# A change to a kernel

A Trainium2 kernel in raw Bass. Each change is traced through the code before it is run; then its result is given, and at the end why.

## The inputs

From the reference program:

~~~python
kernel_name = 'mk_sandwich_d2_jaxref_r8_7ec8b8'
~~~

The reference program's inputs, by name, type and shape:

~~~text
L0_attn_x: float32 [16, 256, 128]
L0_attn_in_proj_w: float32 [128, 512]
L0_attn_conv_w: float32 [256, 4]
L0_attn_conv_b: float32 [256]
L0_attn_x_proj_w: float32 [256, 40]
L0_attn_dt_proj_w: float32 [8, 256]
L0_attn_dt_proj_b: float32 [256]
L0_attn_A_log: float32 [256, 16]
L0_attn_D_param: float32 [256]
L0_attn_out_proj_w: float32 [256, 128]
L0_ffn_wq: float32 [128, 128]
L0_ffn_bq: float32 [128]
L0_ffn_wk: float32 [128, 128]
L0_ffn_bk: float32 [128]
L0_ffn_wv: float32 [128, 128]
L0_ffn_bv: float32 [128]
L0_ffn_wo: float32 [128, 128]
L0_ffn_bo: float32 [128]
L0_ffn_ln1_g: float32 [128]
L0_ffn_ln1_b: float32 [128]
L0_ffn_ln2_g: float32 [128]
L0_ffn_ln2_b: float32 [128]
L0_ffn_wr: float32 [128, 8]
L0_ffn_w1: float32 [8, 128, 512]
L0_ffn_b1: float32 [8, 512]
L0_ffn_w2: float32 [8, 512, 128]
L0_ffn_b2: float32 [8, 128]
L1_attn_W_qkv: float32 [128, 384]
L1_attn_b_qkv: float32 [384]
L1_attn_W_out: float32 [128, 128]
L1_attn_b_out: float32 [128]
L1_ffn_wqkv: float32 [2, 128, 1536]
L1_ffn_q_scale: float32 [2, 64]
L1_ffn_k_scale: float32 [2, 64]
L1_ffn_wo: float32 [2, 512, 128]
L1_ffn_ln_g: float32 [2, 128]
L1_ffn_ln_b: float32 [2, 128]
L1_ffn_w1: float32 [2, 128, 682]
L1_ffn_b1: float32 [2, 682]
L1_ffn_w2: float32 [2, 341, 128]
L1_ffn_b2: float32 [2, 128]
~~~

## The kernel

This version passes the check below. Parts that the changes do not touch are left out, as marked.

~~~python
from contextlib import ExitStack
import numpy as np
import concourse.bass as bass
from concourse import mybir
F32 = mybir.dt.float32
BF16 = mybir.dt.bfloat16
ALU = mybir.AluOpType
ACT = mybir.ActivationFunctionType
AX = mybir.AxisListType
P = 128
NB, T, C = 16, 256, 128
NTOK = NB * T
EPS = 1e-5
def at_least(eng, sem, value):
    if not isinstance(value, int) or value > 0:
        eng.wait_ge(sem, value)
# ... lines 17 to 126 left out
def layout_local(a):
# ... lines 128 to 141 left out
    for n in range(2):
# ... lines 143 to 146 left out
        b1 = np.zeros((2, 384), np.float32)
# ... lines 148 to 162 left out
def phase_mamba(nc, w, x_dram, x1_dram):
    NG, GT, NCH, SQ = 8, 512, 4, 2
# ... lines 165 to 168 left out
    with ExitStack() as ctx:
        m = Arena(nc, ctx, "m")
        ident = m.sb("ident", [P, P])
# ... lines 172 to 233 left out
        with nc.Block() as block:
# ... lines 235 to 290 left out
            def _(pe):
# ... lines 292 to 314 left out
                def project(g, p):
                    pe.wait_ge(u_sb, 4 * g + 3)
                    for h in range(H):
                        last = pe.matmul(pr[1][0:104, :], xp_w[:, h, :], u[p][:, h, :], start=(h == 0), stop=(h == 1))
                    last.then_inc(bc_mm, 1)
# ... lines 320 to 402 left out
            def _(act):
# ... lines 404 to 406 left out
                def copy_xT(g):
# ... lines 408 to 410 left out
                    nc.scalar.copy(xnT[:, :, KC - 1:], pool_view).then_inc(xT_sb, 1)
                def silu(g, p, j):
# ... lines 413 to 416 left out
                    if j < 2:
                        nc.scalar.activation(u[p][:, j, :], bank, ACT.Silu, bias=conv_b[:, j:j + 1]).then_inc(u_sb, 1)
# ... lines 419 to 422 left out
                def bc_high(g, p):
                    act.wait_ge(bc_mm, g + 1)
                    at_least(act, cc_mm, NS * (g - 1))
                    nc.scalar.copy(bc[p][:, :], pr[1][0:96, :]).then_inc(bc_hi, 1)
                    at_least(act, dt_mm, 2 * g)
                    nc.scalar.copy(dtr[96:104, :], pr[1][96:104, :]).then_inc(bc_hi, 1)
                def softplus(g, p):
# ... lines 430 to 437 left out
                    nc.scalar.activation(lnp[:, :, :], e_abs[:, :, :], ACT.Ln, bias=1.0).then_inc(ln_sb, 1)
                def b_copy(g, p, s):
# ... lines 440 to 442 left out
                    nc.scalar.copy(bsb[s % 4][:, :], b_ps[s % 2][:, :]).then_inc(b_sb, 1)
# ... lines 444 to 488 left out
            def _(dve):
# ... lines 490 to 530 left out
                def step_size(g, p, h):
                    dve.wait_ge(ln_sb, g + 1)
                    flat = dt[p][:, h, :, :].rearrange("p q t -> p (q t)")
                    if h == 0:
                        at_least(dve, da_rd, 2 * NS * (g - 1))
                    pre_own.mark(dve.tensor_scalar(flat, pr[h][:, :], dt_b[:, h:h + 1], 0.0, ALU.add, ALU.max))
                    pre_own.settle()
                    dve.tensor_tensor(flat, flat, lnp[:, h, :], ALU.add).then_inc(dt_rd, 1)
# ... lines 539 to 621 left out
                gate(NG - 1, 1)
                post_stats(NG - 1)
                post_add(NG - 1, 1, 16 * (NG // 2 - 1))
        m.clear_semaphores()
# ... lines 626 to 632 stand in the diff
        wq, wk = m.sb("wq", [P, G, P]), m.sb("wk", [P, G, P])
        bq, bk = m.sb("bq", [P, G]), m.sb("bk", [P, G])
        wv, wo = m.sb("wv", [P, C]), m.sb("wo", [P, C])
        bv, bo = m.sb("bv", [P, C]), m.sb("bo", [P, C])
        wr = m.sb("wr", [P, 8])
        g1, b1, g2, b2 = (m.sb(n, [P, 1]) for n in ("g1", "b1", "g2", "b2"))
# ... lines 639 to 643 left out
        hn = m.sb("hn", [P, NCH, C])
        hT = m.sb("hT", [P, T])
        qT = [m.sb(f"qT{i}", [P, G, T]) for i in range(2)]
        kT = [m.sb(f"kT{i}", [P, G, T]) for i in range(2)]
        v = [m.sb(f"v{i}", [P, NCH, NH, HP]) for i in range(2)]
        mpad = m.sb("mpad", [P, NCH, G, P])
        pt = [m.sb(f"pt{i}", [P, J, T]) for i in range(2)]
        oT = m.sb("oT", [P, G, T])
        rsum = m.sb("rsum", [P, NCH, NH])
        o = m.sb("o", [P, NCH, NH, HD])
        oT2 = m.sb("oT2", [P, T])
# ... lines 655 to 659 left out
        h2T = [m.sb(f"h2T{i}", [P, T]) for i in range(2)]
        logit = m.sb("logit", [P, NB * NCH, 8])
        s1 = m.ps("s1", (P, J, T))
        s2 = m.ps("s2", (P, J, T))
        o_ps = m.ps("o_ps", (P, G, T))
        ms = m.ps("ms", (P, G, T))
        half = [ms[:, 2 * i:2 * i + 2, :] for i in range(2)]
        flat = [h.rearrange("p a t -> p (a t)") for h in half]
        w_in, scaled, w_ready = m.sem("w_in"), m.sem("scaled"), m.sem("w_ready")
        x_in = [m.sem(f"x_in{i}") for i in range(PIECES)]
        ln_step, out_step = m.sem("ln_step"), m.sem("out_step")
        var_rd, rstd_rd, var2_rd, rstd2_rd = m.sem("var_rd"), m.sem("rstd_rd"), m.sem("var2_rd"), m.sem("rstd2_rd")
        hn_rd, hT_mm, hT_sb = m.sem("hn_rd"), m.sem("hT_mm"), m.sem("hT_sb")
        q_mm, q_sb, k_mm, k_sb, v_mm, v_sb = (m.sem(n) for n in ("q_mm", "q_sb", "k_mm", "k_sb", "v_mm", "v_sb"))
        pair_mm = m.sem("pair_mm")
        s1_mm, max_rd, m_mm, m_sb = m.sem("s1_mm"), m.sem("max_rd"), m.sem("m_mm"), m.sem("m_sb")
        s2_mm, exp_rd, pv_mm, oT_sb = m.sem("s2_mm"), m.sem("exp_rd"), m.sem("pv_mm"), m.sem("oT_sb")
        oq_mm, o_rd, o2_mm, o2_sb, wo_mm, xa_rd = (m.sem(n) for n in ("oq_mm", "o_rd", "o2_mm", "o2_sb", "wo_mm", "xa_rd"))
        var3_rd, rstd3_rd, h2_rd, h2_mm, h2_sb = (m.sem(n) for n in ("var3_rd", "rstd3_rd", "h2_rd", "h2_mm", "h2_sb"))
        lg_mm, lg_rd = m.sem("lg_mm"), m.sem("lg_rd")
# ... lines 680 to 683 left out
        with nc.Block() as block:
            @block.sync
            def _(sp):
                n = NB * NCH // PIECES
                xv = x1_dram.rearrange("(i c p) n -> i p c n", c=n, p=P)
                sp.dma_start(xn[:, 0:n, :], xv[0]).then_inc(x_in[0], 16)
                loads = ((ident, "ident"), (wq, "wq_pad"), (wk, "wk_pad"), (bq, "bq_pad"), (bk, "bk_pad"),
                         (wv, "L0_ffn_wv"), (wo, "L0_ffn_wo"), (bv, "bv_row"), (bo, "bo_row"), (wr, "L0_ffn_wr"),
                         (g1, "ln1_g_col"), (b1, "ln1_b_col"), (g2, "ln2_g_col"), (b2, "ln2_b_col"))
                for dst, name in loads:
                    sp.dma_start(dst[:], w[name]).then_inc(w_in, 16)
                for i in range(1, PIECES):
                    sp.dma_start(xn[:, i * n:(i + 1) * n, :], xv[i]).then_inc(x_in[i], 16)
                def store(b, p):
                    sp.wait_ge(xa_rd, b + 1)
                    sp.dma_start(xav[b], xa[p][:, :, :]).then_inc(xa_out[p], 16)
                    sp.wait_ge(h2_sb, b + 1)
                    sp.dma_start(h2T_dram[:, bass.ds(b * T, T)], h2T[p][:, :]).then_inc(h2_out[p], 16)
# ... lines 702 to 704 left out
                sp.wait_ge(lg_rd, NB)
# ... lines 706 to 711 left out
            def _(pool):
# ... lines 713 to 716 left out
                def norm_in(b):
                    power(ve, rstd, var_rd, rstd_rd, b)
                    power(ve2, rstd2, var2_rd, rstd2_rd, b)
                def norm_out(b):
                    power(ve3, rstd3, var3_rd, rstd3_rd, b)
                norm_in(0)
                norm_in(1)
                norm_in(2)
                with pool.Fori(0, NB - 3) as b:
                    norm_out(b)
                    norm_in(b + 3)
                for b in range(NB - 3, NB):
                    norm_out(b)
            @block.tensor
            def _(pe):
# ... lines 732 to 744 stand in the diff
                def keys(b):
                    pe.wait_ge(q_sb, G * (b + 1))
                    for g in range(G):
                        last = pe.matmul(ms[:, g, :], wk[:, g, :], hT[:, :], start=True, stop=True)
# ... lines 749 to 754 stand in the diff
                    last.then_inc(v_mm, 1)
                def s1_pair(p, t, js):
                    g, c = t // NCH, t % NCH
                    for j in js:
                        r = slice(HP * j, HP * j + HP)
                        last = pe.matmul(s1[:, j, :], qT[p][r, g, c * P:(c + 1) * P], kT[p][r, g, :], start=True, stop=True)
                    return last
                def s2_pair(p, t, js):
                    g, c = t // NCH, t % NCH
                    for j in js:
                        r = slice(HP * j, HP * j + HP)
                        last = pe.matmul(s2[:, j, :], kT[p][r, g, c * P:(c + 1) * P], qT[p][r, g, :], start=True, stop=True)
                    return last
                def wait_s1(b, t):
                    if t == 0:
                        pe.wait_ge(k_sb, b + 1)
                    at_least(pe, max_rd, 8 * b + t)
                def wait_s2(b, t):
                    if t % NCH == 0:
                        pe.wait_ge(m_sb, G * b + t // NCH + 1)
                    at_least(pe, exp_rd, 8 * b + t)
                def scores(b, p, t, b1, p1, t1, between):
                    wait_s2(b, t)
                    wait_s1(b1, t1)
# ... lines 779 to 781 left out
                    pe.wait_ge(pair_mm, LEAD + 8 * b + t + 1)
                    s1_pair(p1, t1, (1, 3)).then_inc(s1_mm, 1)
                    s2_pair(p, t, (0, 2)).then_inc(s2_mm, 1)
                def first_scores(t):
                    wait_s1(0, t)
                    s1_pair(0, t, (0, 2)).then_inc(pair_mm, 1)
                    pe.wait_ge(pair_mm, t + 1)
                    s1_pair(0, t, (1, 3)).then_inc(s1_mm, 1)
                def last_scores(b, p, t, between):
                    wait_s2(b, t)
                    s2_pair(p, t, (1, 3)).then_inc(pair_mm, 1)
                    between()
                    pe.wait_ge(pair_mm, LEAD + 8 * b + t + 1)
# ... lines 795 to 816 stand in the diff
                    last.then_inc(oq_mm, 1)
                def turn_out(b):
                    pe.wait_ge(o_rd, b + 1)
                    for c in range(NCH):
                        last = pe.transpose(flat[0][:, c * P:(c + 1) * P],
                                            o[:, c, :, :].rearrange("p h d -> p (h d)"), ident[:, :])
                    last.then_inc(o2_mm, 1)
                def project(b):
                    pe.wait_ge(o2_sb, b + 1)
                    for c in range(NCH):
                        last = pe.matmul(flat[1][:, c * P:(c + 1) * P], oT2[:, c * P:(c + 1) * P], wo[:, :],
                                         start=True, stop=True)
                    last.then_inc(wo_mm, 1)
                def h2_transposed(b):
                    pe.wait_ge(h2_rd, b + 1)
                    for c in range(NCH):
                        last = pe.transpose(flat[1][:, c * P:(c + 1) * P], h2n[:, c, :], ident[:, :])
                    last.then_inc(h2_mm, 1)
                def router(b, p):
                    pe.wait_ge(h2_sb, b + 1)
                    for c in range(NCH):
                        last = pe.matmul(flat[0][:, c * 8:(c + 1) * 8], h2T[p][:, c * P:(c + 1) * P], wr[:, :],
                                         start=True, stop=True)
                    last.then_inc(lg_mm, 1)
                def body(b, p, first=False, last=0):
                    q = 1 - p
                    for t in range(8):
                        def between():
                            if t > 0:
                                weigh(b, p, t - 1)
                            elif not first:
                                weigh(b - 1, q, 7)
                        if t < 8 - LEAD:
                            scores(b, p, t, b, p, t + LEAD, between)
                        elif last < 2:
# ... lines 852 to 902 stand in the diff
                    body(2 * k, 0)
                    body(2 * k + 1, 1)
                body(NB - 2, 0, last=1)
                body(NB - 1, 1, last=2)
                weigh(NB - 1, 1, 7)
                pe.wait_ge(lg_rd, NB - 1)
                turn_heads(NB - 1)
                turn_out(NB - 1)
                project(NB - 1)
                h2_transposed(NB - 1)
                router(NB - 1, 1)
            @block.scalar
            def _(act):
                act.wait_ge(w_ready, 1)
# ... lines 917 to 923 stand in the diff
                    at_least(act, s2_mm, 8 * (b - 1))
                    for g in range(G):
                        nc.scalar.activation(qT[p][:, g, :], ms[:, g, :], ACT.Identity, bias=bq[:, g:g + 1]).then_inc(q_sb, 1)
                def exps(b, t):
                    act.wait_ge(s2_mm, 8 * b + t + 1)
                    at_least(act, pv_mm, 8 * b + t - 1)
                    nc.scalar.activation(pt[t % 2][:, :, :], s2[:, :, :], ACT.Exp).then_inc(exp_rd, 1)
# ... lines 931 to 937 stand in the diff
                    nc.scalar.copy(oT2[:, :], flat[0][:, 0:T]).then_inc(o2_sb, 1)
                def h2_affine(b, p, stored):
                    act.wait_ge(h2_mm, b + 1)
                    at_least(act, lg_mm, b - 1)
                    at_least(act, h2_out[p], stored)
                    nc.scalar.activation(h2T[p][:, :], flat[1][:, 0:T], ACT.Identity, bias=b2[:, 0:1],
                                         scale=g2[:, 0:1]).then_inc(h2_sb, 1)
                def body(b, p, first=False, last=0):
# ... lines 946 to 965 stand in the diff
                    body(2 * k, 0)
                    body(2 * k + 1, 1)
                for k in range(1, 2):
# ... lines 969 to 973 left out
                heads_out(NB - 1)
                out_copy(NB - 1)
                h2_affine(NB - 1, 1, 8 * (NB - 2))
            @block.vector
            def _(dve):
# ... lines 979 to 981 left out
                dve.memset(mpad[:, :, :, :], 0.0)
# ... lines 983 to 993 left out
                def stats(b):
                    ln.turn(b)
                    for c in range(NCH):
                        ln.mark(dve.bn_stats(stat[:, c, :], xn[:, bass.ds(b * NCH + c, 1), :].rearrange("p o n -> p (o n)")))
                    ln.settle(apart=True)
                    for c in range(NCH):
# ... lines 1000 to 1005 stand in the diff
                    ln.mark(dve.tensor_tensor(ve2[:, :], ve2[:, :], mv[:, :, 1], ALU.mult))
                    ln.settle()
                    dve.tensor_scalar(ve2[:, :], ve2[:, :], EPS, None, ALU.add).then_inc(var2_rd, 1)
# ... lines 1009 to 1014 stand in the diff
                    for c in range(NCH):
                        row = xn[:, bass.ds(b * NCH + c, 1), :].rearrange("p o n -> p (o n)")
                        ins = dve.tensor_scalar(hn[:, c, :], row, rstd2[:, c:c + 1], None, ALU.mult)
                    ins.then_inc(hn_rd, 1)
                def k_bias(b, p):
                    dve.wait_ge(k_mm, b + 1)
                    at_least(dve, s2_mm, 8 * (b - 1))
                    dve.tensor_tensor(kT[p][:, :, :], ms[:, :, :], bk[:, :].unsqueeze(2).to_broadcast([P, G, T]), ALU.add).then_inc(k_sb, 1)
                def v_bias(b, p):
                    dve.wait_ge(v_mm, b + 1)
                    at_least(dve, pv_mm, 8 * (b - 1))
                    src = flat[0][:, 0:T].rearrange("p (c h d) -> p c h d", c=NCH, h=NH)
                    for c in range(NCH):
                        ins = dve.tensor_tensor(v[p][:, c, :, 0:HD], src[:, c, :, :],
                                                bv[:, :].rearrange("p (h d) -> p h d", h=NH), ALU.add)
                    ins.then_inc(v_sb, 1)
                def row_max(b, t):
                    g, c = t // NCH, t % NCH
                    dve.wait_ge(s1_mm, 8 * b + t + 1)
                    at_least(dve, m_mm, G * (b - 1) + g + 1)
                    dst = mpad[:, c, g, :].rearrange("p (j r) -> p j r", r=HP)[:, :, HD]
# ... lines 1036 to 1042 stand in the diff
                    at_least(dve, o2_mm, b)
                    for c in range(NCH):
                        src = flat[c].rearrange("p (h r) -> p h r", r=HP)
                        out.mark(dve.reciprocal(rsum[:, c, :], src[:, :, HD]))
                    out.settle()
                    for c in range(NCH):
                        src = flat[c].rearrange("p (h r) -> p h r", r=HP)
                        ins = dve.tensor_tensor(o[:, c, :, :], src[:, :, 0:HD],
                                                rsum[:, c, :].unsqueeze(2).to_broadcast([P, NH, HD]), ALU.mult)
                    ins.then_inc(o_rd, 1)
                def residual(b, p, stored):
                    dve.wait_ge(wo_mm, b + 1)
                    at_least(dve, xa_out[p], stored)
                    src = flat[1][:, 0:T].rearrange("p (c n) -> p c n", c=NCH)
                    out.mark(dve.tensor_tensor(ob[:, :, :], src, bo[:, :].unsqueeze(1).to_broadcast([P, NCH, C]), ALU.add))
                    out.settle()
                    dve.tensor_tensor(xa[p][:, :, :], ob[:, :, :], xn[:, bass.ds(b * NCH, NCH), :], ALU.add).then_inc(xa_rd, 1)
                    dve.wait_ge(xa_rd, b + 1)
                    for c in range(NCH):
                        out.mark(dve.bn_stats(stat2[:, c, :], xa[p][:, c, :]))
                    out.settle(apart=True)
                    for c in range(NCH):
                        ins = dve.bn_aggr(mv2[:, c, :], stat2[:, c, :])
                    out.mark(ins)
                    out.settle()
                    dve.tensor_scalar(ve3[:, :], mv2[:, :, 1], EPS, None, ALU.add).then_inc(var3_rd, 1)
                def norm2(b, p):
                    dve.wait_ge(rstd3_rd, b + 1)
                    at_least(dve, h2_mm, b)
                    for c in range(NCH):
                        ins = dve.tensor_scalar(h2n[:, c, :], xa[p][:, c, :], mv2[:, c, 0:1], rstd3[:, c:c + 1],
                                                ALU.subtract, ALU.mult)
                    ins.then_inc(h2_rd, 1)
                def keep_logits(b):
                    dve.wait_ge(lg_mm, b + 1)
                    dve.tensor_copy(logit[:, bass.ds(b * NCH, NCH), :],
                                    flat[0][:, 0:NCH * 8].rearrange("p (c e) -> p c e", c=NCH)).then_inc(lg_rd, 1)
# ... lines 1080 to 1121 stand in the diff
                    dve.wait_ge(x_in[i], 16)
                def turns(k):
                    body(2 * k, 0)
                    body(2 * k + 1, 1)
# ... lines 1126 to 1131 left out
                normalise(NB - 1)
                residual(NB - 1, 1, 8 * (NB - 2))
                norm2(NB - 1, 1)
                keep_logits(NB - 1)
        m.clear_semaphores()
def phase_experts(nc, w, x1_dram, xa_dram, h2T_dram, logit_dram, x2_dram):
    NE, FD, NF, CAP = 8, 512, 4, NTOK // 4
    NG, GT, NCH = 8, 512, 4
# ... lines 1140 to 1143 left out
    with ExitStack() as ctx:
        m = Arena(nc, ctx, "e")
        ident = m.sb("ident", [P, P])
# ... lines 1147 to 1152 left out
        b1 = m.sb("b1", [P, NE, NF])
# ... lines 1154 to 1192 left out
        with nc.Block() as block:
            @block.sync
            def _(sp):
                sp.dma_start(lg[:, :, :], logit_dram).then_inc(l_in, 16)
                for dst, name in ((ident, "ident"), (upto, "upto"), (ones, "ones"), (order, "order"),
                                  (fresh, "fresh"), (w1, "w1"), (w2, "w2"), (b1, "b1"), (b2, "L0_ffn_b2"), (sel, "sel8")):
# ... lines 1199 to 1221 left out
            def _(pe):
                pe.wait_ge(w_in, 16 * NW)
                pe.wait_ge(mk_rd, 1)
                flat = mk[:, :, :, :].rearrange("p a c e -> p (a c e)")
                pe.matmul(h_ps[0][:, :], upto[:, :], flat, start=True, stop=True)
                pe.matmul(h_ps[1][:, :], ones[:, :], flat, start=True, stop=True).then_inc(cum_mm, 1)
                pe.wait_ge(gate_rd, 1)
                for g in range(NG):
                    at_least(pe, gT_cp, g - 1)
                    at_least(pe, gr_own, g - 1)
                    for c in range(NCH):
                        last = pe.transpose(h_ps[g % 2][0:96, c * P:(c + 1) * P], gate3[:, g * NCH + c, :], ident[:, :])
# ... lines 1234 to 1260 left out
                def bias(g):
# ... lines 1262 to 1291 left out
            def _(act):
                act.wait_ge(top_d, 1)
                nc.scalar.activation(pb[:, :, :], lg2[:, :, :], ACT.Exp).then_inc(pb_e, 1)
                for g in range(NG):
                    act.wait_ge(gT_mm, g + 1)
                    nc.scalar.copy(gs[:, g * GT:(g + 1) * GT], h_ps[g % 2][0:96, :]).then_inc(gT_sb, 1)
                    nc.scalar.copy(gT[:, g * GT:(g + 1) * GT], h_ps[g % 2][0:NE, :]).then_inc(gT_cp, 1)
                def relu(g, e, f):
# ... lines 1300 to 1303 left out
                    nc.scalar.activation(hr[e % 2][:, f, :], h_ps[f][:, :], ACT.Relu, bias=b1[:, e, f:f + 1]).then_inc(relu_a, 1)
                def gate_copy(g, e):
# ... lines 1306 to 1308 left out
                    nc.scalar.copy(gb[e % 2][:, :], gb_ps[:, :]).then_inc(gb_sb, 1)
# ... lines 1310 to 1318 left out
            def _(dve):
# ... lines 1320 to 1350 left out
                flat = "p a e c -> p (a e c)"
# ... lines 1352 to 1380 left out
                def relu3(g, e):
# ... lines 1382 to 1384 left out
                    dve.tensor_scalar(hr[e % 2][:, 3, :], h_ps[3][:, :], b1[:, e, 3:4], 0.0, ALU.add, ALU.max).then_inc(relu_v, 1)
# ... lines 1386 to 1447 left out
WIN, HOP, NWIN = 32, 16, 8
WTOK = HOP * (NWIN - 1) + WIN
def phase_windows(nc, w, x2_dram, x3_dram, r_dram):
    NT, TAIL, HD = 18, WTOK - P, 8
    NG, SQ, NCH = NB // 2, 2, 4
# ... lines 1453 to 1455 left out
    with ExitStack() as ctx:
        m = Arena(nc, ctx, "w")
        ident, identb, off = m.sb("ident", [P, P]), m.sb("identb", [P, P], BF16), m.sb("off", [P, 512], BF16)
# ... lines 1459 to 1471 left out
        on, oT = m.sb("on", [P, SQ * NWIN, WIN]), m.sb("oT", [P, 4, SQ * NWIN, HD])
# ... lines 1473 to 1481 left out
        o_ps, y_ps = m.ps("o"), m.ps("y")
# ... lines 1483 to 1485 left out
        v_mm, v_sb, qk_mm, qk_sb = (m.sem(n) for n in ("v_mm", "v_sb", "qk_mm", "qk_sb"))
# ... lines 1487 to 1495 left out
        with nc.Block() as block:
            @block.sync
            def _(sp):
# ... lines 1499 to 1502 left out
                sp.dma_start(ident[:], w["ident"]).then_inc(w_in, 16)
# ... lines 1504 to 1538 left out
            def _(pe):
# ... lines 1540 to 1547 left out
                def values(n):
                    b0, b1 = 3 * n, min(3 * n + 3, NB)
                    bank = (o_ps, y_ps)[n % 2]
                    pe.wait_ge(xT_sb, min(6, 2 * ((b1 - 1 - 4) // 6 + 2)) if b1 > 4 else 2)
                    at_least(pe, v_sb, n - 1)
                    pe.matmul(bank[:, 0:(b1 - b0) * WTOK], wqkv[:, 2 * C:3 * C], xT[:, b0:b1, :].rearrange("p b t -> p (b t)"),
                              start=True, stop=True).then_inc(v_mm, 1)
# ... lines 1555 to 1581 left out
                def weigh(g, i):
                    n = 4 * g + i
                    pe.wait_ge(aT_sb, n + 1)
                    if i == 0:
                        at_least(pe, on_rd, g)
                        if g == 0:
                            pe.wait_ge(v_sb, 6)
# ... lines 1589 to 1594 left out
                def project(g):
                    pe.wait_ge(oT_rd, g + 1)
                    at_least(pe, y_rd, g)
                    for h in range(4):
                        last = pe.matmul(y_ps[:, :], oT[:, h, :, :].rearrange("p k d -> p (k d)"), wx[:, h, :], start=(h == 0), stop=(h == 3))
                    last.then_inc(y_mm, 1)
# ... lines 1601 to 1628 left out
            def _(act):
# ... lines 1630 to 1638 left out
                def copy_v(n):
                    b0, b1 = 3 * n, min(3 * n + 3, NB)
                    act.wait_ge(v_mm, n + 1)
                    nc.scalar.activation(vT[:, b0:b1, :].rearrange("p b t -> p (b t)"), (o_ps, y_ps)[n % 2][:, 0:(b1 - b0) * WTOK],
                                         ACT.Identity, bias=bv[:, 0:1]).then_inc(v_sb, 1)
# ... lines 1644 to 1652 left out
                def copy_a(g, i):
# ... lines 1654 to 1656 left out
                    nc.scalar.copy(aT[i][:, :, :], t_ps[i % 2][:, :].rearrange("p (j t) -> p j t", j=4)).then_inc(aT_sb, 1)
# ... lines 1658 to 1673 left out
            def _(dve):
# ... lines 1675 to 1697 left out
                def bias(b):
# ... lines 1699 to 1701 left out
                def maxima(g, i):
                    dve.wait_ge(s_mm, g + 1)
                    at_least(dve, ex_rd, 16 * g)
                    dve.tensor_reduce(nb[:, :, 2 * i:2 * i + 2], s_ps[i][:, :].rearrange("p (s l k) -> p s l k", s=2, l=2),
                                      AX.X, ALU.max, negate=True).then_inc(nb_rd, 1)
                def divide(g):
# ... lines 1708 to 1718 left out
                    dve.transpose(oT[:, :, :, :].rearrange("p h k d -> p k h d"), on[:, :, :]).then_inc(oT_rd, 1)
                def stats(src, st, mean, dst, done):
                    for c in range(NCH):
                        ln.mark(dve.bn_stats(st[:, c, :], src[:, c, :]))
                    ln.settle(apart=True)
                    for c in range(NCH):
                        ln.mark(dve.bn_aggr(mean[:, c, :], st[:, c, :]))
                    ln.settle()
                    dve.tensor_scalar(dst[:, :], mean[:, :, 1], EPS, None, ALU.add).then_inc(done, 1)
# ... lines 1728 to 1771 left out
def phase_local_attention(nc, w, layer, r_dram, out_dram):
    NH, HD, NP, NCH = 8, 64, 4, 2
# ... lines 1774 to 1778 left out
    with ExitStack() as ctx:
        m = Arena(nc, ctx, tag)
        ident, identb = m.sb("ident", [P, P]), m.sb("identb", [P, P], BF16)
# ... lines 1782 to 1788 left out
        hT = m.sb("hT", [P, T + 1])
# ... lines 1790 to 1794 left out
        qT = [m.sb(f"qT{i}", [P, NP, T]) for i in range(2)]
# ... lines 1796 to 1802 left out
        oT = [m.sb(f"oT{i}", [P, NP, P]) for i in range(2)]
# ... lines 1804 to 1808 left out
        o_ps = m.ps("o")
# ... lines 1810 to 1813 left out
        rT_mm, hT_sb, qk_mm, sq_rd, ss_rd, rinv_rd, qs_rd = (m.sem(n) for n in ("rT_mm", "hT_sb", "qk_mm", "sq_rd", "ss_rd", "rinv_rd", "qs_rd"))
        c12_rd, c3_rd, kn_rd, qkT_mm, qkT_sb, v_mm, v_sb = (m.sem(n) for n in ("c12_rd", "c3_rd", "kn_rd", "qkT_mm", "qkT_sb", "v_mm", "v_sb"))
        s_mm, ss_s, nb_rd, ex_rd, pn_s, pn_rd, pT_mm, pT_sb = (m.sem(n) for n in ("s_mm", "ss_s", "nb_rd", "ex_rd", "pn_s", "pn_rd", "pT_mm", "pT_sb"))
        pv_mm, oT_sb, wo_mm, ro_rd = m.sem("pv_mm"), m.sem("oT_sb"), m.sem("wo_mm"), m.sem("ro_rd")
        NW, U = 7, NCH * NP
        with nc.Block() as block:
# ... lines 1820 to 1862 left out
            def _(pe):
# ... lines 1864 to 1870 left out
                def project_qk(b, c):
                    n = NCH * b + c
                    if c == 0:
                        pe.wait_ge(hT_sb, 2 * (b + 1))
# ... lines 1875 to 1879 left out
                def project_v(b, c):
                    pe.matmul(a_ps[:, :], hT[:, c * P:(c + 1) * P], wqkv[:, 2 * INNER:], start=True, stop=True).then_inc(v_mm, 1)
# ... lines 1882 to 1915 left out
                def weigh(b, p, u):
# ... lines 1917 to 1919 left out
                    if j == 0:
                        at_least(pe, oT_sb, NCH * b + c)
                        if c == 0:
                            pe.wait_ge(v_sb, NCH * (b + 1))
# ... lines 1924 to 1930 left out
                def output(b, c):
                    n = NCH * b + c
                    pe.wait_ge(oT_sb, n + 1)
# ... lines 1934 to 1941 left out
                def body(b, p, i, first=False, last=0):
                    for u in range(U):
# ... lines 1944 to 1961 left out
                        if u == 5 and last < 2:
                            pe.wait_ge(v_sb, NCH * (b + 1) + 1)
# ... lines 1964 to 1966 left out
                        if u == 7:
                            if last == 0:
                                pe.wait_ge(hT_sb, 2 * (b + 3))
                            elif last == 1:
                                pe.wait_ge(v_sb, NCH * NB)
# ... lines 1972 to 1975 left out
                for c in range(NCH):
                    project_qk(0, c)
                    if c == 0:
                        pe.wait_ge(hT_sb, 2)
                    else:
                        pe.wait_ge(v_sb, 1)
                    pe.matmul(a_ps[:, :], hT[:, c * P:(c + 1) * P], wqkv[:, 2 * INNER:], start=True, stop=True).then_inc(v_mm, 1)
# ... lines 1983 to 1999 left out
            def _(act):
                def shift(b):
                    act.wait_ge(rT_mm, b + 1)
                    at_least(act, v_mm, NCH * b)
                    nc.scalar.copy(hT[0:HD, 0:T], a_ps[0:HD, 0:T]).then_inc(hT_sb, 1)
                    nc.scalar.copy(hT[HD:P, 1:T + 1], a_ps[HD:P, 0:T]).then_inc(hT_sb, 1)
# ... lines 2006 to 2011 left out
                def v_copy(b, p, c):
# ... lines 2013 to 2016 left out
                    nc.scalar.copy(v[p][:, c, :], a_ps[:, :]).then_inc(v_sb, 1)
                def qk_copy(b, p, c):
# ... lines 2019 to 2027 left out
                    nc.scalar.copy(qT[p][:, :, cols], qk_ps[:, 0, :].rearrange("p (j t) -> p j t", j=NP)).then_inc(qkT_sb, 1)
                def exps(b, p, u):
# ... lines 2030 to 2034 left out
                    for h in range(2):
                        head = 2 * j + h
                        nc.scalar.activation(pe_[u % 2][:, h, 0:nk], s_ps[u % 2][:, h * 192:h * 192 + nk], ACT.Exp,
                                             bias=nbias[:, u % 2, h:h + 1], scale=qs[p][:, c, head:head + 1],
                                             accum_out=rs[:, u % 2, h:h + 1]).then_inc(ex_rd, 1)
                def p_copy(b, u):
# ... lines 2041 to 2045 left out
                    nc.scalar.copy(pT[u % 2][:, 0:k, :], t_ps[u % 2][:, 0:k * P].rearrange("p (h t) -> p h t", h=k)).then_inc(pT_sb, 1)
                def o_copy(b, c):
# ... lines 2048 to 2050 left out
                    nc.scalar.copy(oT[c][:, :, :], o_ps[:, :].rearrange("p (j t) -> p j t", j=NP)).then_inc(oT_sb, 1)
# ... lines 2052 to 2094 left out
            def _(dve):
# ... lines 2096 to 2130 left out
                def maxima(b, p, u):
                    c, j = u // NP, u % NP
                    n = U * b + u
                    dve.wait_ge(s_mm, n + 1)
                    nk = P if c == 0 else 192
                    if u == 0:
                        dve.wait_ge(qs_rd, NCH * (b + 1))
                    src = s_ps[u % 2][:, 0:384].rearrange("p (h k) -> p h k", h=2)[:, :, 0:nk]
                    at_least(dve, nb_rd, n)
                    dve.tensor_reduce(top[:, :], src, AX.X, ALU.max, negate=True).then_inc(top_s, 1)
                    dve.wait_ge(top_s, n + 1)
                    at_least(dve, ex_rd, 2 * (n - 1))
                    dve.tensor_tensor(nbias[:, u % 2, :], top[:, :], qs[p][:, c, 2 * j:2 * j + 2], ALU.mult).then_inc(nb_rd, 1)
# ... lines 2144 to 2155 left out
                def residual(b, p, i, c):
                    n = NCH * b + c
                    dve.wait_ge(wo_mm, n + 1)
                    if c == 0:
                        at_least(dve, r_out[p], 8 * (b - p))
                    dve.tensor_tensor(ro[p][:, c, :], a_ps[:, 0:C], rt[i][:, c, :], ALU.add).then_inc(ro_rd, 1)
# ... lines 2162 to 2198 left out
def phase_local_ffn(nc, w, layer, r_dram, out_dram, x_dram=None):
    NG, NCH, GT, NF = 8, 4, 512, 3
# ... lines 2201 to 2205 left out
    with ExitStack() as ctx:
        m = Arena(nc, ctx, f"f{layer}")
        ident, down, carry = m.sb("ident", [P, P]), m.sb("down", [P, P]), m.sb("carry", [P, P])
        w1, w2 = m.sb("w1", [P, 2 * NF, P]), m.sb("w2", [P, NF, C])
        b1, b2 = m.sb("b1", [P, 2 * NF]), m.sb("b2", [P, C])
# ... lines 2211 to 2216 left out
        hn = m.sb("hn", [P, NCH, C])
        hT = [m.sb(f"hT{i}", [P, GT]) for i in range(2)]
# ... lines 2219 to 2226 left out
        sh_ps, t_ps, o_ps = m.ps("sh"), m.ps("t"), m.ps("o")
# ... lines 2228 to 2231 left out
        sh_mm, h_rd, ln_s, var_rd, rstd_rd, hn_rd, t_mm, hT_sb = (m.sem(n) for n in ("sh_mm", "h_rd", "ln_s", "var_rd", "rstd_rd", "hn_rd", "t_mm", "hT_sb"))
# ... lines 2233 to 2235 left out
        with nc.Block() as block:
# ... lines 2237 to 2274 left out
            def _(pe):
# ... lines 2276 to 2290 left out
                def hidden(g, p, k):
                    f, part = k // 2, k % 2
                    if k == 0:
                        pe.wait_ge(hT_sb, g + 1)
# ... lines 2295 to 2297 left out
                    pe.matmul(bank[:, :], w1[:, (1 - part) * NF + f, :], hT[p][:, :], start=True, stop=True).then_inc(h_mm, 1)
# ... lines 2299 to 2328 left out
            def _(act):
                act.wait_ge(w_rd, 1)
                def gather(g, p):
                    act.wait_ge(sh_mm, g + 1)
                    at_least(act, hn_rd, g)
                    nc.scalar.copy(h[:, :, HC:], sh_ps[:, 0:NCH * HC].rearrange("p (c n) -> p c n", c=NCH)).then_inc(h_rd, 1)
                    nc.scalar.copy(h[:, :, 0:HC], rt[:, g, :, 0:HC]).then_inc(h_rd, 1)
                def affine(g, p):
                    act.wait_ge(t_mm, g + 1)
                    at_least(act, h_mm, 2 * NF * (g - 1))
                    nc.scalar.activation(hT[p][:, :], t_ps[:, :], ACT.Identity, bias=lb[:, 0:1], scale=lg[:, 0:1]).then_inc(hT_sb, 1)
                def gelu(g, p, f):
                    act.wait_ge(h_mm, 2 * NF * g + 2 * f + 1)
                    at_least(act, hid_rd, NF * (g - 2) + f + 1)
                    nc.scalar.activation(gl[p][:, f, :], h_ps[(p + f) % 2][:, :], ACT.Gelu, bias=b1[:, NF + f:NF + f + 1]).then_inc(gl_rd, 1)
# ... lines 2344 to 2465 left out
~~~

## The check

Each version is built for the chip and then run in the instruction-level simulator with its race detector on. The run must end, and the outputs must be finite and agree with the reference within bounds. A version can fail by a data race, a semaphore race, a deadlock, NaN or inf, wrong values, a read of memory that it has not written, or a refusal by the build. The simulator fills memory that was never written with NaN and refuses most reads of bytes that still belong to an earlier tile. The race detector takes semaphore waits and drains, with what follows from them, as order. Queue order serves between TensorE's matmuls and transposes, except in the row-tile case below; on another engine it does not order a compute instruction's write after an earlier compute instruction's read, whatever the distance. It also counts as data races, when nothing orders them, two engines on one PSUM bank and 32-partition quadrant, reads included; two matmuls from different row tiles of one tiling mode into one bank and quadrant; and two Pool instructions in which different Q7 cores both read or both write the same 16 partitions, the cores being counted from each operand's start partition. A wait on an engine's compute instruction covers its earlier compute instructions. Most reads of SBUF or PSUM bytes last written under another tensor's name are refused, padding included.

## Change 1, to the kernel above

~~~diff
--- before.py
+++ after.py
@@ -626,7 +626,8 @@
 def phase_attention(nc, w, x1_dram, xa_dram, h2T_dram, logit_dram):
     NH, HD, G, J, HP = 16, 8, 4, 4, 32
     NCH = T // P
-    PIECES, LEAD = 4, 4
+    PIECES, LEAD = 4, 6
+    MBANK = (1, 1, 1, 0)
     with ExitStack() as ctx:
         m = Arena(nc, ctx, "a")
         ident = m.sb("ident", [P, P])
@@ -732,13 +733,12 @@
                 pe.wait_ge(w_ready, 1)
                 def ln_transposed(b):
                     pe.wait_ge(hn_rd, b + 1)
-                    at_least(pe, h2_sb, b - 2)
-                    for c in range(NCH):
-                        last = pe.transpose(flat[1][:, c * P:(c + 1) * P], hn[:, c, :], ident[:, :])
+                    at_least(pe, v_sb, b)
+                    for c in range(NCH):
+                        last = pe.transpose(flat[0][:, c * P:(c + 1) * P], hn[:, c, :], ident[:, :])
                     last.then_inc(hT_mm, 1)
                 def queries(b):
                     pe.wait_ge(hT_sb, b + 1)
-                    at_least(pe, m_sb, G * (b - 1) + 2)
                     for g in range(G):
                         last = pe.matmul(ms[:, g, :], wq[:, g, :], hT[:, :], start=True, stop=True)
                     last.then_inc(q_mm, 1)
@@ -749,6 +749,7 @@
                     last.then_inc(k_mm, 1)
                 def values(b):
                     pe.wait_ge(k_sb, b + 1)
+                    at_least(pe, m_sb, G * b)
                     for c in range(NCH):
                         last = pe.matmul(flat[0][:, c * P:(c + 1) * P], hT[:, c * P:(c + 1) * P], wv[:, :],
                                          start=True, stop=True)
@@ -795,22 +796,23 @@
                     s2_pair(p, t, (0, 2)).then_inc(s2_mm, 1)
                 def maxima(b, g):
                     pe.wait_ge(max_rd, 8 * b + 2 * g + 2)
-                    at_least(pe, m_sb, G * b + g)
-                    for c in range(NCH):
-                        last = pe.transpose(flat[0][:, c * P:(c + 1) * P], mpad[:, c, g, :], ident[:, :])
+                    for c in range(NCH):
+                        last = pe.transpose(flat[MBANK[g]][:, c * P:(c + 1) * P], mpad[:, c, g, :], ident[:, :])
                     last.then_inc(m_mm, 1)
                 def weigh(b, p, t):
                     g, c = t // NCH, t % NCH
                     pe.wait_ge(exp_rd, 8 * b + t + 1)
                     if t == 0:
                         pe.wait_ge(v_sb, b + 1)
-                        at_least(pe, oT_sb, b)
+                        at_least(pe, oT_sb, 2 * b - 1)
+                    if t == 4:
+                        at_least(pe, oT_sb, 2 * b)
                     for j in range(J):
                         last = pe.matmul(o_ps[HP * j:HP * j + HP, g, :], v[p][:, c, J * g + j, :], pt[t % 2][:, j, :],
                                          start=(c == 0), stop=(c == NCH - 1), skip_group_check=True)
                     last.then_inc(pv_mm, 1)
                 def turn_heads(b):
-                    pe.wait_ge(oT_sb, b + 1)
+                    pe.wait_ge(oT_sb, 2 * (b + 1))
                     for c in range(NCH):
                         for g in range(G):
                             last = pe.transpose(flat[c][:, g * P:(g + 1) * P], oT[:, g, c * P:(c + 1) * P], ident[:, :])
@@ -852,51 +854,68 @@
                             scores(b, p, t, b + 1, q, t + LEAD - 8, between)
                         else:
                             last_scores(b, p, t, between)
-                        if t == 0:
-                            at_least(pe, lg_rd, b - 1)
-                            maxima(b, 1)
-                            if last < 2:
-                                queries(b + 1)
-                        if t == 1 and last < 2:
+                        if t == 0 and last < 2:
                             keys(b + 1)
+                        if t == 1 and not first:
+                            pe.wait_ge(k_sb, b + 2 if last < 2 else NB)
+                            turn_heads(b - 1)
                         if t == 2:
-                            if last < 2:
-                                values(b + 1)
-                                pe.wait_ge(v_sb, b + 2)
+                            if first:
+                                pe.wait_ge(k_sb, b + 2)
+                            else:
+                                turn_out(b - 1)
                             maxima(b, 2)
-                        if t == 3 and not first:
-                            pe.wait_ge(m_sb, G * b + 3)
-                            turn_heads(b - 1)
-                        if t == 4:
-                            at_least(pe, o_rd, b)
+                        if t == 3:
+                            if not first:
+                                pe.wait_ge(m_sb, G * b + 3)
+                                project(b - 1)
                             maxima(b, 3)
-                            if not first:
-                                pe.wait_ge(m_sb, G * (b + 1))
-                                turn_out(b - 1)
-                        if t == 5 and not first:
-                            project(b - 1)
-                        if t == 6:
-                            if last < 2:
-                                at_least(pe, o2_sb, b)
-                                maxima(b + 1, 0)
-                            if not first:
-                                h2_transposed(b - 1)
-                        if t == 7:
+                        if t == 4 and last < 2:
+                            values(b + 1)
+                            if first:
+                                pe.wait_ge(m_sb, G * b + 3)
+                            else:
+                                pe.wait_ge(xa_rd, b)
+                            maxima(b + 1, 0)
+                        if t == 5:
                             if not first:
                                 if last < 2:
                                     pe.wait_ge(m_sb, G * (b + 1) + 1)
-                                router(b - 1, q)
+                                h2_transposed(b - 1)
                             if last < 1:
                                 ln_transposed(b + 2)
+                        if t == 6:
+                            if not first:
+                                if last < 1:
+                                    pe.wait_ge(hT_sb, b + 3)
+                                elif last < 2:
+                                    pe.wait_ge(v_sb, b + 2)
+                                else:
+                                    pe.wait_ge(m_sb, G * (b + 1))
+                                router(b - 1, q)
+                            if last < 2:
+                                if first:
+                                    pe.wait_ge(m_sb, G * (b + 1) + 1)
+                                maxima(b + 1, 1)
+                        if t == 7 and last < 1:
+                            if not first:
+                                pe.wait_ge(lg_rd, b)
+                            pe.wait_ge(m_sb, G * (b + 1) + 2)
+                            queries(b + 2)
                 ln_transposed(0)
                 queries(0)
                 keys(0)
                 values(0)
-                for t in range(LEAD):
+                for t in range(4):
                     first_scores(t)
-                pe.wait_ge(v_sb, 1)
-                maxima(0, 0)
+                    if t % 2 == 1:
+                        at_least(pe, m_sb, t // 2)
+                        maxima(0, t // 2)
                 ln_transposed(1)
+                for t in range(4, LEAD):
+                    first_scores(t)
+                pe.wait_ge(m_sb, 2)
+                queries(1)
                 body(0, 0, first=True)
                 body(1, 1)
                 with pe.Fori(1, NB // 2 - 1) as k:
@@ -917,7 +936,7 @@
                 def ln_affine(b):
                     act.wait_ge(hT_mm, b + 1)
                     at_least(act, v_mm, b)
-                    nc.scalar.activation(hT[:, :], flat[1][:, 0:T], ACT.Identity, bias=b1[:, 0:1],
+                    nc.scalar.activation(hT[:, :], flat[0][:, 0:T], ACT.Identity, bias=b1[:, 0:1],
                                          scale=g1[:, 0:1]).then_inc(hT_sb, 1)
                 def q_bias(b, p):
                     act.wait_ge(q_mm, b + 1)
@@ -931,7 +950,8 @@
                 def heads_out(b):
                     act.wait_ge(pv_mm, 8 * (b + 1))
                     at_least(act, oq_mm, b)
-                    nc.scalar.copy(oT[:, :, :], o_ps[:, :, :]).then_inc(oT_sb, 1)
+                    for h in range(2):
+                        nc.scalar.copy(oT[:, 2 * h:2 * h + 2, :], o_ps[:, 2 * h:2 * h + 2, :]).then_inc(oT_sb, 1)
                 def out_copy(b):
                     act.wait_ge(o2_mm, b + 1)
                     at_least(act, wo_mm, b)
@@ -946,20 +966,21 @@
                     q = 1 - p
                     for t in range(8):
                         exps(b, t)
-                        if t == 0:
+                        if t == 0 and not first:
+                            heads_out(b - 1)
+                        if t == 2 and not first:
+                            out_copy(b - 1)
+                        if t == 5:
                             if not first:
-                                heads_out(b - 1)
-                            if last < 2:
-                                q_bias(b + 1, q)
-                        if t == 4 and not first:
-                            out_copy(b - 1)
-                        if t == 6 and not first:
-                            h2_affine(b - 1, q, 8 * (b - 1 - q))
+                                h2_affine(b - 1, q, 8 * (b - 1 - q))
+                            if last < 1:
+                                ln_affine(b + 2)
                         if t == 7 and last < 1:
-                            ln_affine(b + 2)
+                            q_bias(b + 2, p)
                 ln_affine(0)
                 q_bias(0, 0)
                 ln_affine(1)
+                q_bias(1, 1)
                 body(0, 0, first=True)
                 body(1, 1)
                 def turns(k):
@@ -1000,6 +1021,7 @@
                         ln.mark(dve.bn_aggr(mv[:, c, :], stat[:, c, :]))
                     ln.settle()
                     dve.tensor_scalar(ve[:, :], mv[:, :, 1], EPS, None, ALU.add).then_inc(var_rd, 1)
+                def norm_once(b):
                     dve.wait_ge(rstd_rd, b + 1)
                     ln.mark(dve.tensor_tensor(ve2[:, :], rstd[:, :], rstd[:, :], ALU.mult))
                     ln.settle()
@@ -1009,6 +1031,7 @@
                     for c in range(NCH):
                         row = xn[:, bass.ds(b * NCH + c, 1), :].rearrange("p o n -> p (o n)")
                         ln.mark(dve.tensor_scalar(row, row, mv[:, c, 0:1], rstd[:, c:c + 1], ALU.subtract, ALU.mult))
+                def norm_twice(b):
                     ln.settle()
                     dve.wait_ge(rstd2_rd, b + 1)
                     at_least(dve, hT_mm, b)
@@ -1036,7 +1059,7 @@
                     dve.tensor_reduce(dst, s1[:, :, :], AX.X, ALU.max, negate=True).then_inc(max_rd, 1)
                 def put_max(b, p, g):
                     dve.wait_ge(m_mm, G * b + g + 1)
-                    dve.tensor_tensor(qT[p][:, g, :], qT[p][:, g, :], flat[0][:, 0:T], ALU.add).then_inc(m_sb, 1)
+                    dve.tensor_tensor(qT[p][:, g, :], qT[p][:, g, :], flat[MBANK[g]][:, 0:T], ALU.add).then_inc(m_sb, 1)
                 def normalise(b):
                     dve.wait_ge(oq_mm, b + 1)
                     out.turn(b)
@@ -1080,42 +1103,52 @@
                 def body(b, p, first=False, last=0):
                     q = 1 - p
                     for t in range(8):
+                        if t == 0 and last < 1:
+                            stats(b + 2)
+                        if t == 1 and last < 2:
+                            k_bias(b + 1, q)
+                        if t == 2 and not first:
+                            normalise(b - 1)
+                        if t == 3:
+                            put_max(b, p, 2)
+                            if last < 1:
+                                norm_once(b + 2)
+                        if t == 4:
+                            put_max(b, p, 3)
+                            if not first:
+                                residual(b - 1, q, 8 * (b - 1 - q))
+                        if t == 5:
+                            if last < 2:
+                                put_max(b + 1, q, 0)
+                                v_bias(b + 1, q)
+                            if not first:
+                                norm2(b - 1, q)
+                            if last < 1:
+                                norm_twice(b + 2)
+                        if t == 7:
+                            if last < 2:
+                                put_max(b + 1, q, 1)
+                            if not first:
+                                keep_logits(b - 1)
                         if t < 8 - LEAD:
                             row_max(b, t + LEAD)
                         elif last < 2:
                             row_max(b + 1, t + LEAD - 8)
-                        if t == 0:
-                            put_max(b, p, 1)
-                        if t == 1 and last < 2:
-                            k_bias(b + 1, q)
-                        if t == 2:
-                            if last < 2:
-                                v_bias(b + 1, q)
-                            put_max(b, p, 2)
-                        if t == 3 and not first:
-                            normalise(b - 1)
-                        if t == 4:
-                            put_max(b, p, 3)
-                        if t == 5:
-                            if not first:
-                                residual(b - 1, q, 8 * (b - 1 - q))
-                            if last < 1:
-                                stats(b + 2)
-                        if t == 6:
-                            if last < 2:
-                                put_max(b + 1, q, 0)
-                            if not first:
-                                norm2(b - 1, q)
-                        if t == 7 and not first:
-                            keep_logits(b - 1)
                 dve.wait_ge(x_in[0], 16)
                 stats(0)
+                norm_once(0)
+                norm_twice(0)
                 k_bias(0, 0)
                 v_bias(0, 0)
-                for t in range(LEAD):
+                for t in range(4):
                     row_max(0, t)
-                put_max(0, 0, 0)
+                    if t % 2 == 1:
+                        put_max(0, 0, t // 2)
                 stats(1)
+                norm_once(1)
+                norm_twice(1)
+                for t in range(4, LEAD):
+                    row_max(0, t)
                 body(0, 0, first=True)
                 body(1, 1)
                 for i in range(1, PIECES):
~~~

### Trace

1. Hunks, in order.
 - Header: LEAD goes 4 to 6, and MBANK=(1,1,1,0) is new. `ms` holds 4×256×4 = 4096 bytes, so flat[0] is its first bank and flat[1] its second.
 - PE `ln_transposed` now writes flat[0] with a wait on v_sb. `queries` loses its m_sb wait, and `values` gains m_sb ≥ 4b.
 - PE `maxima` writes flat[MBANK[g]] and drops its m_sb wait. `weigh` and `turn_heads` count oT_sb by two per batch.
 - The PE body and prologue are reordered around those banks; queries(b+2) ends body b.
 - ACT: `ln_affine` reads flat[0], `heads_out` makes two copies, and the body is reordered with q_bias(b+2).
 - DVE: `stats` is split into stats, norm_once and norm_twice. `put_max` reads flat[MBANK[g]]. The body is reordered, with row_max last in each t.
 - Pool, SP and the semaphore declarations are untouched.

2. PE prologue, banks.
 - ln_transposed(0) writes bank 0. queries(0) waits hT_sb ≥ 1, so that bank has been read. keys waits q_sb ≥ 4, values waits k_sb ≥ 1.
 - maxima(0,0) goes to bank 1, and v_bias reads bank 0; these are different banks. k_sb ≥ 1 already covers the k_bias read of bank 1.
 - maxima(0,1) follows `at_least(pe, m_sb, t // 2)` = 1. ln_transposed(1) waits v_sb ≥ 1 before bank 0.
 - queries(1) comes after `pe.wait_ge(m_sb, 2)` and hT_sb ≥ 2, so the removed wait inside `queries` is replaced at this call.

3. Prologue progress.
 - ACT runs ln_affine(0), q_bias(0), ln_affine(1) (v_mm ≥ 1) and q_bias(1).
 - DVE runs row_max 0 to 3 with put_max 0 and 1, then stats(1), norm_once(1) and norm_twice(1), which raise hn_rd to 2.
 - PE needs hn_rd ≥ 2 only after maxima(0,1), whose transposes do not depend on it. Then s1 units 4 and 5 go out, and DVE takes them. Pool has in(0) and in(1) ready. The prologue completes.

4. Body 0 (first=True).
 - t=0: s1 unit 6, then keys(1) with q_sb ≥ 8. DVE runs stats(2) and row_max(0,6).
 - t=1: s1 unit 7; DVE does k_bias(1), so k_sb = 2.
 - t=2: PE waits k_sb ≥ 2, then maxima(0,2) writes bank 1.
 - t=3: maxima(0,3) writes bank 0. DVE does put_max(0,2), then norm_once(2), whose rstd comes from Pool's in(2).
 - t=4: values(1) waits m_sb ≥ 4. maxima(1,0) needs max_rd ≥ 10, met by row_max(1,1) at DVE t=3.
 - t=5: DVE does put_max(1,0), v_bias(1) and norm_twice(2). PE ln_transposed(2) waits v_sb ≥ 2 and hn_rd ≥ 3.
 - t=6: maxima(1,1) after m_sb ≥ 5. t=7: queries(2) after m_sb ≥ 6 and hT_sb ≥ 3.
 Body 0 runs, because Pool's first three norm_in calls precede any norm_out.

5. Is the halved oT_sb wait enough? In body 1, weigh(1,0) waits oT_sb ≥ 1, after the first half of heads_out(0) has read o_ps's first bank (g 0,1). weigh(1,4) waits ≥ 2 before g=2. turn_heads(0) waits ≥ 2. The counts agree with two increments per batch.

6. Body 1, banks at t=1 to t=3. turn_heads(0) follows k_sb ≥ 3. turn_out(0) waits o_rd ≥ 1, so normalise has read both banks. maxima(1,2) then writes bank 1 and needs max_rd ≥ 14, met by unit (1,5) in body 0. project(0) follows m_sb ≥ 7. DVE at t=3 can therefore pass put_max(1,2).

7. The split of `stats` moves waits relative to Pool, which the diff leaves alone. Its program is
 `norm_in(0)`, `norm_in(1)`, `norm_in(2)`, then `with pool.Fori(0, NB - 3) as b: norm_out(b); norm_in(b + 3)`.
 Pool's order is thus in0, in1, in2, out0, in3, out1, in4, and so on. out0 is `power(ve3, rstd3, var3_rd, rstd3_rd, 0)`, which needs var3_rd of batch 0; in3 needs var_rd and then var2_rd of batch 3. The body of `power` is left out, but its arguments are a source, a destination, a ready semaphore, a done semaphore and the batch.

8. Does DVE still give var3_rd for batch b-1 before it needs rstd of batch b+2? In the earlier body, t=5 ran `residual(b - 1, ...)` first and `stats(b + 2)` after it, so out(b-1) came before in(b+2) on both engines. After the change:
 - t=0: `stats(b + 2)` raises var_rd.
 - t=3: `norm_once(b + 2)` begins with `dve.wait_ge(rstd_rd, b + 1)` for its own b.
 - t=4: `residual(b - 1, ...)` is the only place that raises var3_rd.
 At b=1, stats(3) makes var_rd 4. At t=3 norm_once(3) waits rstd_rd ≥ 4. Pool has done three norm_in calls, so rstd_rd is 3. The fourth sits behind out(0), which needs var3_rd ≥ 1. That count comes from residual(0) at DVE t=4, behind the blocked wait. Could another call supply it? residual(0) is made only in body(1), and the second residual call printed is for NB-1. Could Pool pass out(0)? One engine has one instruction stream, and the Trainium skill calls GpSimd's queue strict FIFO. Neither side moves.

9. Correction to one possible escape: norm_in(2) is ahead of the loop, so body 0 escapes, but batch 3 is the first one inside the loop. The cycle is therefore met on the first non-first body, independent of timing. PE then stops at t=4 on `pe.wait_ge(xa_rd, b)` = 1, and ACT starves after it.

10. Remaining places, briefly. ln marks stay in the order stats, norm_once, norm_twice; norm_twice opens with `ln.settle()`, which covers the marked reads of mv and rstd. The internals of that helper are left out. Bank 0 in t=5 to t=7 is guarded by v_sb, hT_sb and lg_rd; bank 1 by m_sb and h2_sb. No unordered access shows before the stall.

11. Weighing. The bank and buffer accesses traced through body 0 and early body 1 are each closed by a wait. The Pool/DVE cycle at batch 3 (rstd_rd ≥ 4 against var3_rd ≥ 1) is certain on every schedule and needs no data. The forecast is a deadlock in the second body of the attention phase, with DVE in norm_once(3) and Pool in norm_out(0).

Verdict before the run: it deadlocks (chance of passing: 3 in 100).

### Result

The version deadlocked.

~~~text
DeadlockException: Deadlock detected!
simulate(): machine quiescent with 46 timeline(s) still parked — deadlock:
  core 0 I-21709: parked on SemWait { wait: SyncWait { sync_type: semaphore, id: 175, ant_name: Some("a_xa_rd"), wait_mode: sem_ge_reg, wait_value: None, wait_reg: Some("SP_tmp_4346") }, receive_overhead_ns: 0 }
  core 0 I-4406: parked on SemWait { wait: SyncWait { sync_type: semaphore, id: 176, ant_name: Some("a_var3_rd"), wait_mode: sem_ge_reg, wait_value: None, wait_reg: Some("Pool_tmp_4403") }, receive_overhead_ns: 35 }
  core 0 I-4755: parked on SemWait { wait: SyncWait { sync_type: semaphore, id: 163, ant_name: Some("a_max_rd"), wait_mode: sem_ge_imm, wait_value: Some(18), wait_reg: None }, receive_overhead_ns: 29 }
[cut]
~~~

## Trying a fix

Step 8 found it: Pool's `a_var3_rd` wait is `norm_out(0)`, holding `norm_in(3)` back from `norm_once(3)`. The line with `a_max_rd` 18 is likely PE's unit (2,2), whose count `row_max(2, 1)` supplies behind `norm_once(3)`. SP lacks `a_xa_rd`. The message is cut.

~~~diff
--- before.py
+++ after.py
@@ -724,8 +724,9 @@
                 norm_in(1)
                 norm_in(2)
-                with pool.Fori(0, NB - 3) as b:
+                norm_in(3)
+                with pool.Fori(0, NB - 4) as b:
                     norm_out(b)
-                    norm_in(b + 3)
-                for b in range(NB - 3, NB):
+                    norm_in(b + 4)
+                for b in range(NB - 4, NB):
                     norm_out(b)
             @block.tensor
~~~

Pool now serves batch b+2 before `norm_out(b - 1)`, the order in which DVE raises `var_rd`, `var2_rd` and `var3_rd`. Each batch still gets one call of each: four inputs ahead, twelve in the loop, four outputs after it. The later bodies never ran; their bank waits and the tail recount as closed, body 15 through `max_rd` 126. The left-out helpers and a race hidden by the stall are the remaining risk. Chance of passing: 85 in 100.

The patched version passed the check.

The pass confirms that the Pool order held the cycle and that the reordered banks and counts hold in the simulator; the patched version was not run on a chip. It cures the fault and keeps every line of the change. What goes is only the old Pool order, in which `norm_out(b)` preceded `norm_in(b + 3)`. Moving `norm_once(b + 2)` behind `residual(b - 1, ...)` on DVE is another place, untested, and would take back the change's order of those two calls. The recount before the run stops short in body 15: `wait_s1(15, 7)` needs `max_rd` 127 and `maxima(15, 3)` needs 128, and `row_max(15, 6)` and `row_max(15, 7)` supply them.

## Why change 1 failed

Two in-order streams that serve each other deadlock when one waits for a service that stands, in the other, behind a wait for a signal that the first gives only later. The rule comes from the code's waits plus in-order streams.

The Pool order stood in the first passing kernel. There `residual(b - 1, ...)` came before `stats(b + 2)` at t=5, and `stats` held the rstd wait, so both engines agreed.

A chip would hang too: the Trainium skill's page on debugging hangs names an unsatisfiable set of semaphore waits as a cause; not run there.

The trace in hindsight. The forecast was right, and by the real cause. Steps 7 and 8 decided it, and the parked `a_var3_rd` wait confirms the Pool side.

Step 9 is false where it says "PE then stops at t=4 on `pe.wait_ge(xa_rd, b)` = 1". `scores` comes first at t=4, and its `wait_s1(2, 2)` needs max_rd ≥ 18. DVE stops before `row_max(2, 1)`, so 17 have been given, and PE never reaches the `xa_rd` wait.

Step 10's view of the `ln` helper rests on left-out lines, and step 7 notes that the body of `power` is left out. The patched version's pass settles the doubts about banks and `ln` marks for the checker. No second fault showed.

To carry over. When a split or reordered routine on one engine moves a wait ahead of work that feeds a helper engine, compare the waits and signals with the helper's service order. No wait for a result may stand ahead of a signal that the helper needs before it can give that result. Check this through the prologue, the loop and the tail; here it failed at the first trip of the helper's loop.
